# A change to a kernel

A Trainium2 kernel in raw Bass. Each change is traced through the code before it is run; then its result is given, and at the end why.

## The inputs

From the reference program:

~~~python
kernel_name = 'mk_cond_resid_d4_seqx_r4_8e9143'
~~~

The reference program's inputs, by name, type and shape:

~~~text
x: float32 [16, 256, 256]
itok_B_0_7: int32 [16]
condB_zX: float32 [16]
condB_zY: float32 [16]
condB_zR: float32 [16]
fside_BxSxS_0: float32 [16, 256, 256]
itok_B_18_1004: int32 [16]
itok_B_0_2: int32 [16]
L0_cond_weight: float32 [8, 256, 256]
L0_cond_bias: float32 [8, 256]
L2_cond_Wq: float32 [256, 256]
L2_cond_bq: float32 [256]
L2_cond_Wk: float32 [256, 256]
L2_cond_bk: float32 [256]
L2_cond_Wv: float32 [256, 256]
L2_cond_bv: float32 [256]
L2_cond_Wo: float32 [256, 256]
L2_cond_bo: float32 [256]
L2_cond_b_prev: float32 [1, 1, 256]
L2_cond_b_self: float32 [1, 1, 256]
L3_cond_wi: float32 [5, 256, 1024]
L3_cond_wo: float32 [5, 1024, 256]
L3_cond_swi: float32 [2, 256, 1024]
L3_cond_swo: float32 [2, 1024, 256]
L3_cond_g1: float32 [768, 256]
L3_cond_g2: float32 [256, 3]
~~~

## The kernel

This version passes the check below. Parts that the changes do not touch are left out, as marked.

~~~python
from contextlib import ExitStack
import numpy as np
import concourse.bass as bass
from concourse import mybir
ALU = mybir.AluOpType
ACT = mybir.ActivationFunctionType
F32 = mybir.dt.float32
F32R = mybir.dt.float32r
BF16 = mybir.dt.bfloat16
F16 = mybir.dt.float16
I32 = mybir.dt.int32
AX_X = mybir.AxisListType.X
P = 128
B = 16
S = 256
D = 256
C = D // P
H = 16
DH = D // H
SCALE = 1.0 / DH ** 0.5
HALF = H // 2
F = 1024
FC = F // P
NE = 3
CHOSEN = 2
STEPS = 4
LSTEPS = NE * STEPS
VW = 3 * DH + 1
ROWS_MAX = 3 * DH + 1
# ... lines 30 to 54 stand in the diff
def in_turn(i, names=BODY):
    for name in names:
# ... lines 57 to 67 stand in the diff
        return
    eng.wait_ge(sem, value)
def build(nc, x, side, seq_len, subject, label, z, w0, b0, wqkvo, vecs, wi, wo, swi, swo,
          g1, g2, consts, iota, out):
    with ExitStack() as ctx:
        def sb(name, shape, dt=F32):
            return ctx.enter_context(nc.sbuf_tensor(name, shape, dt))
        def bank(name):
            return ctx.enter_context(nc.psum_tensor(name, [P, 512], F32))
        def sem(name):
            return ctx.enter_context(nc.semaphore(name))
        exp_hi = sb("exp_hi", [P, NE, 2 * C * F], F32R)
        exp_lo = sb("exp_lo", [P, NE, 2 * C * F], F32R)
# ... lines 81 to 83 left out
        gate1 = sb("gate1", [P, NE * C, D])
        gate2 = sb("gate2", [P, C, 3])
        ident = sb("ident", [P, P])
        head_ones = sb("head_ones", [P, C * H])
        lap_mats = sb("lap_mats", [P, 4 * P], F32R)
        vec = sb("vec", [P, C, NVEC])
        ebias = sb("ebias", [P, 3, C])
# ... lines 91 to 95 left out
        x_nat = sb("x_nat", [P, C, D])
        s_nat = sb("s_nat", [P, C, D])
        w0_nat = sb("w0_nat", [P, C, D])
# ... lines 99 to 109 stand in the diff
        s_lo = sb("s_lo", [P, C, S], F32R)
        p_hi = sb("p_hi", [P, C, S], F32R)
# ... lines 112 to 119 stand in the diff
        x3_lo = sb("x3_lo", [P, C, S], F32R)
        q_rows = sb("q_rows", [P, HALF, S], F32R)
        k_rows = sb("k_rows", [P, HALF, S], F32R)
        v_self = sb("v_self", [P, C, D])
        v_cols = sb("v_cols", [P, C, H, VW], BF16)
        s_self = sb("s_self", [P, C, H])
        s_max = sb("s_max", [P, C, H])
        d_self = sb("d_self", [P, C, H])
        p_self = sb("p_self", [P, C, H])
        max_rows = sb("max_rows", [H, 2, S], F32R)
        mask_rows = max_rows[:, 0, :]
        prob = sb("prob", [P, NPROB, 2 * S])
        prob_hi = sb("prob_hi", [P, NPROB, 2 * S], F16)
        prob_lo = sb("prob_lo", [P, NPROB, 2 * S], F16)
        den = sb("den", [P, C, H])
        hid_hi = sb("hid_hi", [P, 2, 2 * S], F32R)
        hid_lo = sb("hid_lo", [P, 2, 2 * S], F32R)
        e_out = sb("e_out", [P, NE, C, S])
        gate_h = sb("gate_h", [P, C, P])
        gate_s = sb("gate_s", [P, 12])
        out_nat = sb("out_nat", [P, C, D])
        mask_dram = nc.dram_tensor("mask_scratch", (B, S), F32R, kind="Internal").ap()
        front_bank = [bank("front0"), bank("front1")]
        pv_bank = [bank("pv0"), bank("pv1")]
        hid_bank = [bank("hid0"), bank("hid1")]
        out_bank = [bank("out0"), bank("out1")]
# ... lines 146 to 155 left out
        small_in = sem("small_in")
        raw_in = sem("raw_in")
        filled = sem("filled")
# ... lines 159 to 165 stand in the diff
        k_placed = sem("k_placed")
        mask_placed = sem("mask_placed")
        max_placed = sem("max_placed")
# ... lines 169 to 176 left out
        pv_done = sem("pv_done")
# ... lines 178 to 183 left out
        wo_done = sem("wo_done")
# ... lines 185 to 191 left out
        e_out_done = sem("e_out_done")
        gate_done = sem("gate_done")
        gate_relu = sem("gate_relu")
# ... lines 195 to 200 stand in the diff
        early_link = sem("early_link")
        attention_link = sem("attention_link")
        wo_link = sem("wo_link")
        rest_link = sem("rest_link")
        def front_psum(name):
            return front_bank[USE[name] % 2]
        def chunked(t):
            return t[:, :].rearrange("p (c t) -> p c t", c=C)
        def wait_filled(eng, i, name):
            wait(eng, filled, NU, i, USE[name] + 1)
        def wait_freed_dve(eng, i, name):
            wait(eng, freed_dve, len(DVE_ORDER), i, DVE_ORDER.index(name) + 1)
# ... lines 213 to 219 stand in the diff
        def expert_w(part, e):
            w_in = part[:, e, 0:C * F].rearrange("p (k f) -> p k f", k=C)
# ... lines 222 to 225 left out
        def _(sp):
# ... lines 227 to 234 left out
            def load_small(b, who):
                sp.dma_start(b0_sb[:, :], b0[bass.ds(who, 1)].rearrange("o p c -> (o p) c")).then_inc(small_in, 16)
                sp.dma_start(z_sb[:, :], z[bass.ds(b, 1)].to_broadcast([P, 3])).then_inc(small_in, 16)
# ... lines 238 to 240 left out
            def load_wo(kind):
                sp.dma_start(raw[:, :].rearrange("p (f d) -> p f d", d=D),
                             wo[bass.ds(kind, 1)].rearrange("o (f p) d -> p (o f) d", p=P)).then_inc(raw_in, 16)
# ... lines 244 to 250 left out
            def place(rows, part, first_row, done):
                for e in range(2):
                    sp.dma_start(rows[64 * e + first_row:64 * e + first_row + DH, :, :].bitcast(F32),
                                 part[64 * e:64 * e + 64, :, :].bitcast(F32)).then_inc(done, 16)
            def stage(name, i):
                first = isinstance(i, int) and i == 0
                if name == "xT":
                    nxt = (i + 1) % B
                    wait_filled(sp, i, "xT")
# ... lines 260 to 263 left out
                elif name == "wT":
                    who = chooser(subject_sb, (i + 1) % B, w0.shape[0])
                    wait_filled(sp, i, "wT")
                    load_w0(who)
                elif name == "sT":
                    wait_filled(sp, i, "sT")
# ... lines 270 to 273 left out
                elif name == "q":
                    wait(sp, hi_done, NHI, i, HI_OF["q"])
                    place(q_rows, p_hi, 0, q_placed)
                    place(q_rows, p_hi, 2 * DH, q_placed)
                elif name == "lap":
                    wait_freed_dve(sp, i, "q")
                    place(q_rows, p_lo, DH, q_placed)
# ... lines 281 to 283 left out
                    if first:
                        sp.wait_ge(w_split, 2)
# ... lines 286 to 295 stand in the diff
                elif name == "mT":
                    wait_freed_dve(sp, i, "mT")
# ... lines 298 to 305 left out
                elif name == "wo_load":
                    kind = chooser(label_sb, i, wo.shape[0])
                    wait(sp, w_split, PARTS, i, 5)
                    load_wo(kind)
                elif name == "out1":
# ... lines 311 to 323 left out
            sp.dma_start(vec[:, :, :], vecs).then_inc(consts_in, 16)
            sp.dma_start(e_out[:, 0, :, :].rearrange("p c t -> p (c t)"), consts[:, P:5 * P]).then_inc(consts_in, 16)
            sp.dma_start(head_ones[:, :], consts[:, 5 * P:5 * P + C * H]).then_inc(consts_in, 16)
            sp.dma_start(iota_sb[:, :], iota).then_inc(consts_in, 16)
            sp.dma_start(len_sb[:, :], seq_len).then_inc(consts_in, 16)
            sp.dma_start(gate1[:, :, :], g1.rearrange("(k p) f -> p k f", p=P)).then_inc(consts_in, 16)
            sp.dma_start(gate2[:, :, :], g2.rearrange("(k p) f -> p k f", p=P)).then_inc(consts_in, 16)
# ... lines 331 to 349 left out
            sp.wait_ge(small_in, 32 * (B + 1))
            sp.wait_ge(stored, 16 * (B + 1))
        @block.tensor
        def _(pe):
# ... lines 354 to 357 left out
            def linear(n):
                return (lin_hi[:, n, :].rearrange("p (k f) -> p k f", k=C),
                        lin_lo[:, n, :].rearrange("p (k f) -> p k f", k=C))
            def feature_major(psum, w, a_hi, a_lo):
                for c in range(C):
                    for k in range(C):
                        last = product(psum[:, c * S:(c + 1) * S], w[0][:, k, c * P:(c + 1) * P],
                                       w[1][:, k, c * P:(c + 1) * P], a_hi[:, k, :], a_lo[:, k, :], k == 0, k == C - 1)
                return last
# ... lines 367 to 378 left out
            def open_bank(i, name):
                u, seq = USE[name] - 2, i
                if u < 0:
                    u, seq = u + NU, i - 1
                (wait_freed_act if USES[u] in ACT_FREES else wait_freed_dve)(pe, seq, USES[u])
                return front_bank[USE[name] % 2]
            def attend(i, h):
# ... lines 386 to 397 left out
                last.then_inc(pv_done, 1)
            def front(name, i):
# ... lines 400 to 413 left out
                elif name == "x1":
                    wait_freed_dve(pe, i, "wT")
                    last = feature_major(psum, (p_hi, p_lo), x_hi, x_lo)
                elif name == "ks":
                    wait_freed_dve(pe, i, "sT")
                    last = feature_major(psum, linear(1), s_hi, s_lo)
                elif name == "q":
                    last = feature_major(psum, linear(0), s_hi, s_lo)
                elif name == "lap":
# ... lines 423 to 429 left out
                        nc.tensor.matmul(acc, across, x_hi[:, 1 - c, :], start=False, stop=False)
                        last = nc.tensor.matmul(acc, across, x_lo[:, 1 - c, :], start=False, stop=True)
# ... lines 432 to 438 stand in the diff
                                                    head_ones[:, c * H:(c + 1) * H], start=(c == 0), stop=(c == C - 1))
                elif name == "kp":
                    wait(pe, x2_split, 1, i, 1)
                    last = feature_major(psum, linear(1), x_hi, x_lo)
                elif name == "vp":
                    last = token_major(psum, linear(2), x_hi, x_lo)
                elif name[0] == "S":
                    h = int(name[1:])
                    if h == 0:
                        wait(pe, q_placed, 16 * 6, i, 16 * 6)
                        wait(pe, k_placed, 16 * 6, i, 16 * 6)
                        wait(pe, mask_placed, 16, i, 16)
                    at, slot = 64 * (h // HALF), h % HALF
                    for t in range(C):
                        last = nc.tensor.matmul(psum[:, t * S:(t + 1) * S], q_rows[at:at + ROWS_MAX, slot, t * P:(t + 1) * P],
                                                k_rows[at:at + ROWS_MAX, slot, :], start=True, stop=True)
                elif name == "mT":
                    wait(pe, max_done, 1, i, 1)
                    for t in range(C):
                        last = nc.tensor.transpose(psum[0:H, t * P:(t + 1) * P], s_max[:, t, :], ident[:, :])
# ... lines 459 to 487 left out
            def project(s, j):
# ... lines 489 to 491 left out
                if s and s % STEPS == 0:
                    wait(pe, e_out_done, NE, j, e)
                for f in range(2):
                    n = 2 * (s % STEPS) + f
                    if e == CHOSEN and f == 0:
                        wait(pe, w_split, PARTS, j, 6 + s % STEPS)
                    for c in range(C):
                        last = product(out_bank[c][:, 0:S], hi[:, n, c * P:(c + 1) * P], lo[:, n, c * P:(c + 1) * P],
# ... lines 500 to 502 left out
            def rest(name, j):
                if name == "aT":
                    wait(pe, att_done, 1, j, 1)
# ... lines 506 to 528 stand in the diff
                    t = int(name[3])
                    if t == 0:
                        wait(pe, mixed, 1, j, 1)
                    wait(pe, hid_split, LSTEPS, j, LSTEPS - 1 + t)
                    for c in range(C):
                        last = nc.tensor.transpose(hid_bank[t][:, c * P:(c + 1) * P],
                                                   e_out[:, CHOSEN, c, t * P:(t + 1) * P], ident[:, :])
# ... lines 536 to 538 left out
            for c in range(C):
                for k in range(C):
                    at = k * D + c * P
                    nc.tensor.matmul(pv_bank[0][:, c:c + 1], raw[:, at:at + P], vec[:, k, B_SELF:B_SELF + 1],
                                     start=(k == 0), stop=(k == C - 1))
            for c in range(C):
                for k in range(C):
                    at = C * D + k * D + c * P
                    last = nc.tensor.matmul(pv_bank[0][:, 2 + 2 * c:4 + 2 * c], raw[:, at:at + P],
                                            vec[:, k, B_PREV:B_PREV + 2], start=(k == 0), stop=(k == C - 1))
# ... lines 549 to 556 left out
            for i in range(FIRST):
                for name, seq in in_turn(i):
                    stage(name, seq)
            with pe.Fori(FIRST, LAST) as i:
                for name, seq in in_turn(i):
                    stage(name, seq)
            for i in range(LAST, B + 2):
                for name, seq in in_turn(i):
                    stage(name, seq)
        @block.scalar
        def _(act):
            def round_hi(i, name, dst, bias=None):
                wait_filled(act, i, name)
                psum = chunked(front_psum(name))
                if bias is None:
                    last = nc.scalar.activation(dst[:, :, :], psum, ACT.Copy)
                else:
                    for c in range(C):
                        last = nc.scalar.activation(dst[:, c, :], psum[:, c, :], ACT.Identity, bias=bias[:, c:c + 1])
# ... lines 576 to 589 stand in the diff
                    for c in range(C):
                        last = nc.scalar.activation(ksT[:, c, :], psum[:, c, :], ACT.Identity, bias=ebias[:, 1, c:c + 1])
                    last.then_inc(freed_act, 1)
# ... lines 593 to 600 stand in the diff
                elif name == "vp":
                    wait_filled(act, i, name)
                    psum = chunked(front_psum(name))
                    for t in range(C):
                        last = nc.scalar.activation(v_cols[:, t, :, 0:DH], psum[:, t, :].rearrange("p (h d) -> p h d", d=DH), ACT.Copy)
                    last.then_inc(v_hi, 1)
                elif name == "mT":
                    wait(act, d_self_done, 1, i, 1)
                    nc.scalar.activation(p_self[:, :, :], d_self[:, :, :], ACT.Exp, scale=SCALE).then_inc(p_self_done, 1)
                elif name[0] == "E":
                    h = int(name[1:])
                    wait_filled(act, i, name)
# ... lines 613 to 622 stand in the diff
                nc.scalar.activation(exp_hi[:, CHOSEN, first:last], raw[:, at:at + last - first], ACT.Copy).then_inc(chosen_hi, 1)
            def keep_output(e, j):
                wait(act, step_done, LSTEPS, j, (e + 1) * STEPS)
                for c in range(C):
                    last = nc.scalar.activation(e_out[:, e, c, :], out_bank[c][:, 0:S], ACT.Copy)
                last.then_inc(e_out_done, 1)
# ... lines 629 to 637 stand in the diff
                elif name[:-1] == "wo_part":
                    n, size = int(name[-1]), C * F // STEPS
                    chosen_hi_part(C * F + n * size, C * F + (n + 1) * size, 2, j)
                elif name[0] == "H":
# ... lines 642 to 645 left out
                    nc.scalar.activation(hid_hi[:, s % 2, :], hid_bank[s % 2][:, :], ACT.Relu).then_inc(hid_hi_done, 1)
                elif name[0] == "P" and int(name[1:]) % STEPS == STEPS - 1:
                    keep_output(int(name[1:]) // STEPS, j)
# ... lines 649 to 654 stand in the diff
                    if t == 0:
                        wait(act, stored, 16, j, 16)
                    nc.scalar.activation(out_nat[:, t, :], hid_bank[t][:, 0:D], ACT.Copy).then_inc(out_copied, 1)
            act.wait_ge(consts_set, 4)
            act.wait_ge(rows_set, 3)
            def stage(name, seq):
                if name in USE:
                    front(name, seq)
                else:
                    rest(name, seq)
            for i in range(FIRST):
                for name, seq in in_turn(i):
                    stage(name, seq)
            with act.Fori(FIRST, LAST) as i:
                for name, seq in in_turn(i):
                    stage(name, seq)
            for i in range(LAST, B + 2):
                for name, seq in in_turn(i):
                    stage(name, seq)
        @block.vector
        def _(dve):
            link_sems = {"early": early_link, "attention": attention_link, "wo": wo_link, "rest": rest_link}
            linked = dict.fromkeys(LINKS, 0)
            def link(ins, stretch, seq):
                linked[stretch] += 1
                ins.then_inc(link_sems[stretch], 1)
                wait(dve, link_sems[stretch], LINKS[stretch], seq, linked[stretch])
            def lo_part(i, name, hi, lo, bias=None):
                wait(dve, hi_done, NHI, i, HI_OF[name])
                psum = chunked(front_psum(name))
                if bias is None:
                    return nc.vector.tensor_tensor(lo[:, :, :], psum, hi[:, :, :].bitcast(F32), ALU.subtract)
                for c in range(C):
                    last = nc.vector.scalar_tensor_tensor(lo[:, c, :], psum[:, c, :], bias[:, c:c + 1],
                                                          hi[:, c, :].bitcast(F32), ALU.add, ALU.subtract)
                return last
            def front(name, i):
                def linkf(ins):
                    link(ins, "early" if name in EARLY else "attention", i)
                def split(src, hi, lo):
                    linkf(nc.vector.tensor_copy(hi[:, :, :], src[:, :, :]))
                    return nc.vector.tensor_tensor(lo[:, :, :], src[:, :, :], hi[:, :, :].bitcast(F32), ALU.subtract)
                psum = chunked(front_psum(name)) if name in USE else None
                if name == "xT":
                    lo_part(i, name, x_hi, x_lo).then_inc(freed_dve, 1)
                elif name == "wT":
# ... lines 701 to 722 stand in the diff
                    nc.vector.scalar_tensor_tensor(react[:, :, :], psum, z_sb[:, 0:1], react[:, :, :],
                                                   ALU.mult, ALU.add).then_inc(freed_dve, 1)
# ... lines 725 to 744 stand in the diff
                        nc.vector.tensor_tensor(v_rest[:, t, :].rearrange("p (h d) -> p h d", d=DH), v, first, ALU.subtract)
                        last = nc.vector.tensor_tensor(second, v, first, ALU.subtract)
                    last.then_inc(freed_dve, 1)
                    for c in range(C):
                        nc.vector.tensor_scalar(x2b[:, c, :], react[:, c, :], vec[:, c, BO:BO + 1], None, ALU.add)
                elif name[0] == "S":
                    h = int(name[1:])
                    wait_filled(dve, i, name)
                    nc.vector.tensor_reduce(s_max[:, :, h:h + 1], psum, AX_X, ALU.max).then_inc(freed_dve, 1)
                    if h == H - 1:
# ... lines 755 to 757 left out
                        nc.vector.tensor_tensor(d_self[:, :, :], s_self[:, :, :], s_max[:, :, :], ALU.subtract
                                                ).then_inc(d_self_done, 1)
                elif name == "mT":
                    wait_filled(dve, i, name)
                    rows = front_psum(name)[0:H, 0:S]
# ... lines 763 to 771 stand in the diff
                    half = 0 if name == "E9" else 1
                    wait(dve, pv_done, H, i, HALF * (half + 1))
                    wait(dve, own_done, 1, i, 1)
                    heads = slice(HALF * half, HALF * (half + 1))
                    cols = slice(HALF * DH * half, HALF * DH * (half + 1))
                    for t in range(C):
                        sums = pv_bank[t][:, 0:HALF * VW].rearrange("p (h w) -> p h w", w=VW)
                        nc.vector.tensor_reduce(att[:, t, cols].rearrange("p (h d) -> p h d", d=DH),
                                                sums[:, :, 0:3 * DH].rearrange("p h (g d) -> p h d g", g=3), AX_X, ALU.add)
                        last = nc.vector.tensor_tensor(den[:, t, heads], sums[:, :, 3 * DH], p_self[:, t, heads], ALU.add)
                    last.then_inc(pv_freed, 1)
                    wait(dve, pv_freed, 2, i, half + 1)
                    nc.vector.tensor_tensor(att[:, :, cols], att[:, :, cols], v_self[:, :, cols], ALU.add)
                    linkf(nc.vector.reciprocal(den[:, :, heads], den[:, :, heads]))
                    for t in range(C):
                        by_head = att[:, t, cols].rearrange("p (h d) -> p h d", d=DH)
                        last = nc.vector.tensor_tensor(by_head, by_head, den[:, t, heads].unsqueeze(2).to_broadcast([P, HALF, DH]),
                                                       ALU.mult)
                    if half == 1:
                        last.then_inc(att_done, 1)
            def rest(name, j):
                def linke(ins):
                    link(ins, "wo" if name == "wo" else "rest", j)
                if name == "aT":
# ... lines 796 to 806 stand in the diff
                elif name[0] == "H":
                    s = int(name[1:])
# ... lines 809 to 835 stand in the diff
                        rest(name, seq)
                assert all(n in (0, LINKS[stretch]) for stretch, n in linked.items()), linked
# ... lines 838 to 840 left out
            nc.vector.tensor_tensor(lin_lo[:, :, :].rearrange("p n f -> p (n f)"), raw[:, :],
                                    lin_hi[:, :, :].rearrange("p n f -> p (n f)").bitcast(F32), ALU.subtract).then_inc(lin_split, 1)
            dve.wait_ge(consts_in, 16 * 10)
            nc.vector.tensor_copy(lap_mats[:, :], e_out[:, 0, :, :].rearrange("p c t -> p (c t)")).then_inc(consts_set, 1)
            nc.vector.tensor_copy(len_f[:, :], len_sb[:, :]).then_inc(consts_set, 1)
            dve.wait_ge(consts_set, 3)
            nc.vector.tensor_scalar(mask_rows, iota_sb[:, :], len_f[:, :], MASKED, ALU.is_ge, ALU.mult).then_inc(mask_set, 1)
            dve.wait_ge(bias_done, 1)
            nc.vector.tensor_tensor(ebias[:, 0, :], pv_bank[0][:, 0:2], vec[:, :, BQ], ALU.add)
            nc.vector.tensor_tensor(ebias[:, 1, :], pv_bank[0][:, 3:6:2], vec[:, :, BK], ALU.add)
            nc.vector.tensor_tensor(ebias[:, 2, :], pv_bank[0][:, 2:6:2], vec[:, :, BK], ALU.add).then_inc(consts_set, 1)
# ... lines 852 to 859 left out
        def _(pool):
            def split_shared(n):
# ... lines 862 to 865 left out
                nc.gpsimd.tensor_tensor(exp_lo[:, n // 2, cols], raw[:, :], exp_hi[:, n // 2, cols].bitcast(F32),
                                        ALU.subtract).then_inc(w_split, 1)
            def split_chosen(first, last, n, j):
                wait(pool, chosen_hi, PARTS, j, n)
                at = first % (C * F)
                nc.gpsimd.tensor_tensor(exp_lo[:, CHOSEN, first:last], raw[:, at:at + last - first],
                                        exp_hi[:, CHOSEN, first:last].bitcast(F32), ALU.subtract).then_inc(w_split, 1)
            def stage(name, i):
                first = isinstance(i, int) and i == 0
                if first and name in ("xT", "sT", "lap", "S0"):
                    split_shared(("xT", "sT", "lap", "S0").index(name))
                elif name == "wi_part":
                    split_chosen(0, C * F, 1, i)
# ... lines 879 to 884 stand in the diff
                        second, third = (v_cols[:, t, :, n * DH:(n + 1) * DH] for n in (1, 2))
                        last = nc.gpsimd.tensor_tensor(third, v_rest[:, t, :].rearrange("p (h d) -> p h d", d=DH), second, ALU.subtract)
                    last.then_inc(v_split, 1)
                elif name == "mT":
                    wait(pool, p_self_done, 1, i, 1)
# ... lines 890 to 896 stand in the diff
                                            ALU.subtract).then_inc(prob_split_pool, 1)
            nc.gpsimd.memset(q_rows[:, :, :].bitcast(F32), 1.0).then_inc(rows_set, 1)
            nc.gpsimd.memset(k_rows[:, :, :].bitcast(F32), 1.0).then_inc(rows_set, 1)
            nc.gpsimd.memset(v_cols[:, :, :, :], 1.0).then_inc(rows_set, 1)
            pool.wait_ge(rows_set, 3)
            for i in range(FIRST):
                for name, seq in in_turn(i):
                    stage(name, seq)
            with pool.Fori(FIRST, LAST) as i:
                for name, seq in in_turn(i):
                    stage(name, seq)
            for i in range(LAST, B + 2):
                for name, seq in in_turn(i):
                    stage(name, seq)
def kernel(**inputs):
    import concourse.bacc as bacc
    from concourse.bass_utils import run_bass_kernel_spmd as run
    a = {k: np.ascontiguousarray(v) for k, v in inputs.items()}
# ... lines 915 to 923 left out
    lap = np.zeros((D, D), np.float32)
    for m in range(D):
        lap[m, m] = -2.0
# ... lines 927 to 950 left out
~~~

## The check

Each version is built for the chip and then run in the instruction-level simulator with its race detector on. The run must end, and the outputs must be finite and agree with the reference within bounds. A version can fail by a data race, a semaphore race, a deadlock, NaN or inf, wrong values, a read of memory that it has not written, or a refusal by the build. The simulator fills memory that was never written with NaN and refuses most reads of bytes that still belong to an earlier tile.

## Change 1, to the kernel above

~~~diff
--- before.py
+++ after.py
@@ -30,25 +30,30 @@
 ROWS_EXP = ROWS_MAX + 2
 MASKED = -1.0e30
 EARLY = ["xT", "wT", "sT", "x1", "ks", "q", "lap", "vs"]
-ATTENTION = (["kp", "self", "vp"] + [f"S{h}" for h in range(H)] + ["mT"] + [f"E{h}" for h in range(H)])
+ATTENTION = (["kp", "vp", "self"] + [f"S{h}" for h in range(H)] + ["mT"] + [f"E{h}" for h in range(H)])
 USES = EARLY + ATTENTION
 USE = {name: n for n, name in enumerate(USES)}
 NU = len(USES)
 assert NU % 2 == 0
 ACT_FREES = {"ks", "vs"} | {f"E{h}" for h in range(H)}
 ACT_ORDER = [x for x in USES if x in ACT_FREES]
-def own_order(names):
-    return [x for name in names if name != "q" for x in ([name, "q"] if name == "lap" else [name])]
-DVE_ORDER = [x for x in own_order(USES) if x not in ACT_FREES]
+DVE_ORDER = [x for x in USES if x not in ACT_FREES and x != "q"]
+DVE_ORDER.insert(DVE_ORDER.index("lap") + 1, "q")
 HI_OF = {name: n + 1 for n, name in enumerate(["xT", "wT", "sT", "q", "kp"])}
 NHI = len(HI_OF)
-STEP = [("kp", ""), ("self", ""), ("vp", "H0 H1 P0"), ("S1", "H2 wo_part0"), ("S3", "P1 wo_part1"), ("S5", "H3 wo_part2"),
-        ("S7", "P2 wo_part3"), ("S9", "H4"), ("S11", "P3"), ("S13", "H5"), ("S15", "P4 H6"), ("mT", "P5 H7 P6"),
-        ("E1", "H8"), ("E3", "P7"), ("E5", "H9"), ("E7", "P8"), ("E9", "H10"), ("E11", "P9"), ("E13", "H11"), ("E15", "P10"),
-        ("pvend", ""), ("xT", "P11"), ("wT", ""), ("sT", "att gate"), ("x1", ""), ("ks", "wi_part logits"), ("q", "aT"),
-        ("lap", "mix"), ("vs", "wo wo_load out0 out1")]
+STEP = [("kp", ""), ("vp", "H0"), ("self", "H1 P0"), ("S1", "H2 wo_part0"), ("S3", "P1 wo_part1"), ("S5", "H3 wo_part2"),
+        ("S7", "P2 wo_part3"), ("S9", "H4"), ("S11", "P3"), ("S13", "H5"), ("S15", "P4 gate0 H6"), ("mT", "P5 H7 P6"),
+        ("E1", "H8"), ("E3", "P7"), ("E5", "H9"), ("E7", "P8 gate1"), ("E9", "H10"), ("E11", "P9"), ("E13", "H11"), ("E15", "P10"),
+        ("pvend", ""), ("xT", "P11"), ("wT", ""), ("sT", "att gate2"), ("x1", "aT"), ("ks", "logits"), ("q", "mix"),
+        ("lap", "wo"), ("vs", "wi_part wo_load out0 out1")]
+DVE_LATER = {"H2": "S2", "H3": "S6", "H4": "S10", "H5": "S14"}
 AFTER = {name: rest.split() for name, rest in STEP}
 BODY = [x for stage in ATTENTION + ["pvend"] + EARLY for x in [stage] + AFTER.get(stage, [])]
+DVE_BODY = [x for x in BODY if x != "q"]
+DVE_BODY.insert(DVE_BODY.index("lap") + 1, "q")
+for name, later in DVE_LATER.items():
+    DVE_BODY.remove(name)
+    DVE_BODY.insert(DVE_BODY.index(later) + 1, name)
 LAG = {x: 0 if x in EARLY else 1 if x in ATTENTION + ["pvend", "att", "aT", "wo", "wi_part", "wo_load"] else 2 for x in BODY}
 PARTS = 5
 FIRST, LAST = 2, B
@@ -57,11 +62,11 @@
         if not isinstance(i, int) or 0 <= i - LAG[name] < B:
             yield name, i - LAG[name]
 NPROB = 3
-DVE_LO = [h for h in range(H) if h % 2]
-N_LO_DVE = [sum(g in DVE_LO for g in range(h + 1)) for h in range(H)]
+DVE_PARTS = [h for h in range(H) if h % 2]
+N_LO_DVE = [sum(g in DVE_PARTS for g in range(h + 1)) for h in range(H)]
 N_LO_POOL = [h + 1 - N_LO_DVE[h] for h in range(H)]
 BQ, BK, BO, BV, B_PREV, B_SELF, NVEC = range(7)
-LINKS = {"early": 7, "attention": 3, "wo": 2, "rest": 6}
+LINKS = {"early": 5, "attention": 3 + H // 2, "wo": 2, "rest": 3}
 def wait(eng, sem, per_turn, turn, n):
     value = turn * per_turn + n
     if isinstance(value, int) and value <= 0:
@@ -99,11 +104,11 @@
         b0_sb = sb("b0_sb", [P, C])
         z_sb = sb("z_sb", [P, 3])
         z_neg = sb("z_neg", [P, 1])
-        z_one = sb("z_one", [P, 1])
+        z_mid = sb("z_mid", [P, 1])
         x1T = sb("x1T", [P, C, S])
         att = sb("att", [P, C, D])
-        att_hi = sb("att_hi", [P, C, S], F32R)
-        att_lo = sb("att_lo", [P, C, S], F32R)
+        ak_hi = sb("ak_hi", [P, C, S], F32R)
+        ak_lo = sb("ak_lo", [P, C, S], F32R)
         x_hi = sb("x_hi", [P, C, S], F32R)
         x_lo = sb("x_lo", [P, C, S], F32R)
         s_hi = sb("s_hi", [P, C, S], F32R)
@@ -112,8 +117,8 @@
         p_lo = sb("p_lo", [P, C, S], F32R)
         ksT = sb("ksT", [P, C, S])
         react = sb("react", [P, C, S])
-        lapy = sb("lapy", [P, C, S])
-        v_rest = lapy
+        beside = sb("beside", [P, C, S])
+        v_rest = beside
         x2b = sb("x2b", [P, C, S])
         x3T = sb("x3T", [P, C, S])
         x3_hi = sb("x3_hi", [P, C, S], F32R)
@@ -159,7 +164,13 @@
         freed_act = sem("freed_act")
         freed_dve = sem("freed_dve")
         hi_done = sem("hi_done")
+        xb_done = sem("xb_done")
+        z_set = sem("z_set")
         x1_split = sem("x1_split")
+        beside_done = sem("beside_done")
+        react_done = sem("react_done")
+        q_summed = sem("q_summed")
+        qk_done = sem("qk_done")
         x2_split = sem("x2_split")
         x3_split = sem("x3_split")
         q_placed = sem("q_placed")
@@ -195,6 +206,10 @@
         logits_done = sem("logits_done")
         logits_read = sem("logits_read")
         gate_exp = sem("gate_exp")
+        gate_set = sem("gate_set")
+        scaled = sem("scaled")
+        x3_read = sem("x3_read")
+        mix_link = sem("mix_link")
         mixed = sem("mixed")
         out_copied = sem("out_copied")
         stored = sem("stored")
@@ -213,7 +228,7 @@
         def wait_freed_act(eng, i, name):
             wait(eng, freed_act, len(ACT_ORDER), i, ACT_ORDER.index(name) + 1)
         def wait_prob_split(eng, i, h):
-            if h in DVE_LO:
+            if h in DVE_PARTS:
                 wait(eng, prob_split_dve, N_LO_DVE[-1], i, N_LO_DVE[h])
             elif h >= 0:
                 wait(eng, prob_split_pool, N_LO_POOL[-1], i, N_LO_POOL[h])
@@ -286,10 +301,10 @@
                         load_shared(2)
                 elif name == "kp":
                     wait(sp, hi_done, NHI, i, HI_OF["kp"])
-                    place(k_rows, p_hi, 0, k_placed)
-                    place(k_rows, p_hi, DH, k_placed)
+                    place(k_rows, ak_hi, 0, k_placed)
+                    place(k_rows, ak_hi, DH, k_placed)
                     wait_freed_dve(sp, i, "kp")
-                    place(k_rows, p_lo, 2 * DH, k_placed)
+                    place(k_rows, ak_lo, 2 * DH, k_placed)
                 elif name == "vp" and first:
                     sp.wait_ge(w_split, 3)
                     load_shared(3)
@@ -432,7 +447,7 @@
                 elif name == "vs":
                     last = token_major(psum, linear(2), s_hi, s_lo)
                 elif name == "self":
-                    wait_freed_dve(pe, i, "q")
+                    wait(pe, qk_done, 1, i, 1)
                     for t in range(C):
                         for c in range(C):
                             last = nc.tensor.matmul(psum[:, t * H:(t + 1) * H], ksT[:, c, t * P:(t + 1) * P],
@@ -506,23 +521,24 @@
                     transposed(pv_bank[0], att).then_inc(att_turned, 1)
                 elif name == "wo":
                     wait(pe, att_split, 1, j, 1)
-                    feature_major(pv_bank[1], linear(3), att_hi, att_lo).then_inc(wo_done, 1)
+                    feature_major(pv_bank[1], linear(3), ak_hi, ak_lo).then_inc(wo_done, 1)
                 elif name[0] == "H":
                     hidden(int(name[1:]), j)
                 elif name[0] == "P":
                     project(int(name[1:]), j)
-                elif name == "gate":
-                    wait(pe, e_out_done, NE, j, NE)
-                    for c in range(C):
-                        for n in range(NE * C):
-                            e = (CHOSEN, 0, 1)[n // C]
-                            last = nc.tensor.matmul(out_bank[0][:, c:c + 1], gate1[:, n, c * P:(c + 1) * P],
-                                                    e_out[:, e, n % C, 0:1], start=(n == 0), stop=(n == NE * C - 1))
-                    last.then_inc(gate_done, 1)
+                elif name[:-1] == "gate":
+                    e = int(name[-1])
+                    wait(pe, e_out_done, NE, j, e + 1)
+                    for c in range(C):
+                        for k in range(C):
+                            last = nc.tensor.matmul(out_bank[c][:, S:S + 1], gate1[:, (e + 1) % NE * C + k, c * P:(c + 1) * P],
+                                                    e_out[:, e, k, 0:1], start=(e == 0 and k == 0), stop=(e == NE - 1 and k == C - 1))
+                    if e == NE - 1:
+                        last.then_inc(gate_done, 1)
                 elif name == "logits":
                     wait(pe, gate_relu, 1, j, 1)
                     for c in range(C):
-                        last = nc.tensor.matmul(out_bank[1][:, 0:3], gate_h[:, c, :], gate2[:, c, :],
+                        last = nc.tensor.matmul(out_bank[0][:, 0:3], gate_h[:, c, :], gate2[:, c, :],
                                                 start=(c == 0), stop=(c == C - 1))
                     last.then_inc(logits_done, 1)
                 elif name in ("out0", "out1"):
@@ -576,14 +592,20 @@
                 last.then_inc(hi_done, 1)
             def front(name, i):
                 if name == "xT":
-                    wait_filled(act, i, name)
-                    nc.scalar.activation(x1T[:, :, :], chunked(front_psum(name)), ACT.Copy)
                     round_hi(i, name, x_hi)
+                    wait(act, small_in, 32, i, 32)
+                    psum = chunked(front_psum(name))
+                    for c in range(C):
+                        last = nc.scalar.activation(x1T[:, c, :], psum[:, c, :], ACT.Identity, bias=b0_sb[:, c:c + 1])
+                    last.then_inc(xb_done, 1)
                 elif name == "wT":
-                    wait(act, k_placed, 16 * 6, i - 1, 16 * 6)
                     round_hi(i, name, p_hi)
                 elif name == "sT":
                     round_hi(i, name, s_hi)
+                elif name == "x1":
+                    wait_freed_dve(act, i, name)
+                    nc.scalar.activation(react[:, :, :], x1T[:, :, :], ACT.Identity, bias=z_mid[:, :], scale=z_neg[:, :]
+                                         ).then_inc(react_done, 1)
                 elif name == "ks":
                     wait_filled(act, i, name)
                     psum = chunked(front_psum(name))
@@ -593,8 +615,7 @@
                 elif name == "q":
                     round_hi(i, name, p_hi, ebias[:, 0, :])
                 elif name == "kp":
-                    wait(act, q_placed, 16 * 6, i, 16 * 6)
-                    round_hi(i, name, p_hi, ebias[:, 2, :])
+                    round_hi(i, name, ak_hi, ebias[:, 2, :])
                 elif name == "vs":
                     wait_filled(act, i, name)
                     nc.scalar.activation(v_self[:, :, :], chunked(front_psum(name)), ACT.Copy).then_inc(freed_act, 1)
@@ -613,10 +634,12 @@
                     if h >= NPROB:
                         wait_prob_split(act, i, h - NPROB)
                     psum = front_psum(name)
-                    nc.scalar.activation(prob[:, h % NPROB, :], psum[:, :], ACT.Exp, scale=SCALE)
-                    if h >= NPROB:
-                        wait(act, pv_done, H, i, h - NPROB + 1)
-                    nc.scalar.activation(prob_hi[:, h % NPROB, :], psum[:, :], ACT.Exp, scale=SCALE).then_inc(freed_act, 1)
+                    last = nc.scalar.activation(prob[:, h % NPROB, :], psum[:, :], ACT.Exp, scale=SCALE)
+                    if h not in DVE_PARTS:
+                        if h >= NPROB:
+                            wait(act, pv_done, H, i, h - NPROB + 1)
+                        last = nc.scalar.activation(prob_hi[:, h % NPROB, :], psum[:, :], ACT.Exp, scale=SCALE)
+                    last.then_inc(freed_act, 1)
             def chosen_hi_part(first, last, loaded, j):
                 wait(act, raw_in, 32, j, 16 * (4 + loaded))
                 at = first % (C * F)
@@ -629,9 +652,10 @@
             def rest(name, j):
                 if name == "aT":
                     wait(act, att_turned, 1, j, 1)
+                    wait(act, k_placed, 16 * 6, j, 16 * 6)
                     psum = chunked(pv_bank[0])
                     for c in range(C):
-                        last = nc.scalar.activation(att_hi[:, c, :], psum[:, c, :], ACT.Identity, bias=vec[:, c, BV:BV + 1])
+                        last = nc.scalar.activation(ak_hi[:, c, :], psum[:, c, :], ACT.Identity, bias=vec[:, c, BV:BV + 1])
                     last.then_inc(att_hi_done, 1)
                 elif name == "wi_part":
                     chosen_hi_part(0, C * F, 1, j)
@@ -649,6 +673,11 @@
                 elif name == "logits":
                     wait(act, logits_read, 1, j, 1)
                     nc.scalar.activation(gate_s[:, 4:7], gate_s[:, 1:4], ACT.Exp).then_inc(gate_exp, 1)
+                elif name == "mix":
+                    wait(act, gate_set, 1, j, 1)
+                    for e in (CHOSEN, 0, 1):
+                        n = 9 + (e + 1) % NE
+                        nc.scalar.activation(e_out[:, e, :, :], e_out[:, e, :, :], ACT.Copy, scale=gate_s[:, n:n + 1]).then_inc(scaled, 1)
                 elif name in ("out0", "out1"):
                     t = int(name[3])
                     wait(act, hid_filled, LSTEPS + C, j, LSTEPS + t + 1)
@@ -701,22 +730,19 @@
                     lo_part(i, name, p_hi, p_lo).then_inc(freed_dve, 1)
                 elif name == "sT":
                     lo_part(i, name, s_hi, s_lo).then_inc(freed_dve, 1)
+                    wait(dve, small_in, 32, i, 32)
+                    nc.vector.tensor_scalar(z_neg[:, :], z_sb[:, 2:3], -1.0, None, ALU.mult)
+                    linkf(nc.vector.scalar_tensor_tensor(z_mid[:, :], z_sb[:, 1:2], -2.0, z_sb[:, 2:3], ALU.mult, ALU.add))
+                    nc.vector.tensor_scalar(z_mid[:, :], z_mid[:, :], 1.0, None, ALU.add)
                 elif name == "x1":
                     wait_filled(dve, i, name)
-                    wait(dve, small_in, 32, i, 32)
-                    nc.vector.tensor_scalar(z_neg[:, :], z_sb[:, 2:3], -1.0, None, ALU.mult)
-                    nc.vector.tensor_scalar(z_one[:, :], z_sb[:, 2:3], 1.0, None, ALU.add)
-                    nc.vector.scalar_tensor_tensor(x1T[:, 0, :], psum[:, 0, :], b0_sb[:, 0:1], x1T[:, 0, :], ALU.add, ALU.add)
-                    nc.vector.scalar_tensor_tensor(x1T[:, 1, :], psum[:, 1, :], b0_sb[:, 1:2], x1T[:, 1, :],
-                                                   ALU.add, ALU.add).then_inc(freed_dve, 1)
+                    nc.vector.tensor_tensor(x1T[:, :, :], psum, x1T[:, :, :], ALU.add).then_inc(freed_dve, 1)
                     wait_freed_dve(dve, i, name)
                     split(x1T, x_hi, x_lo).then_inc(x1_split, 1)
-                    nc.vector.tensor_tensor(lapy[:, :, 1:S - 1], x1T[:, :, 0:S - 2], x1T[:, :, 2:S], ALU.add)
-                    linkf(nc.vector.tensor_scalar(lapy[:, :, 0:S:S - 1], x1T[:, :, 1:S - 1:S - 3], 2.0, None, ALU.mult))
-                    linkf(nc.vector.scalar_tensor_tensor(lapy[:, :, :], x1T[:, :, :], -2.0, lapy[:, :, :], ALU.mult, ALU.add))
-                    linkf(nc.vector.tensor_scalar(react[:, :, :], x1T[:, :, :], z_neg[:, :], z_one[:, :], ALU.mult, ALU.add))
+                    wait(dve, react_done, 1, i, 1)
                     linkf(nc.vector.tensor_tensor(react[:, :, :], react[:, :, :], x1T[:, :, :], ALU.mult))
-                    linkf(nc.vector.scalar_tensor_tensor(react[:, :, :], lapy[:, :, :], z_sb[:, 1:2], react[:, :, :],
+                    wait(dve, beside_done, 1, i, 1)
+                    linkf(nc.vector.scalar_tensor_tensor(react[:, :, :], beside[:, :, :], z_sb[:, 1:2], react[:, :, :],
                                                          ALU.mult, ALU.add))
                 elif name == "lap":
                     wait_filled(dve, i, name)
@@ -725,20 +751,16 @@
                     wait_freed_dve(dve, i, name)
                     split(react, x_hi, x_lo).then_inc(x2_split, 1)
                 elif name == "q":
-                    lo_part(i, name, p_hi, p_lo, ebias[:, 0, :])
-                    wait_freed_act(dve, i, "ks")
-                    for c in range(C):
-                        last = nc.vector.scalar_tensor_tensor(ksT[:, c, :], psum[:, c, :], ebias[:, 0, c:c + 1],
-                                                              ksT[:, c, :], ALU.add, ALU.mult)
-                    last.then_inc(freed_dve, 1)
+                    lo_part(i, name, p_hi, p_lo, ebias[:, 0, :]).then_inc(freed_dve, 1)
                 elif name == "self":
                     wait_filled(dve, i, name)
                     nc.vector.tensor_copy(s_self[:, :, :], front_psum(name)[:, 0:C * H].rearrange("p (t h) -> p t h", h=H)
                                           ).then_inc(freed_dve, 1)
                 elif name == "kp":
-                    lo_part(i, name, p_hi, p_lo, ebias[:, 2, :]).then_inc(freed_dve, 1)
+                    lo_part(i, name, ak_hi, ak_lo, ebias[:, 2, :]).then_inc(freed_dve, 1)
                 elif name == "vp":
                     wait(dve, v_hi, 1, i, 1)
+                    wait(dve, qk_done, 1, i, 1)
                     for t in range(C):
                         v = psum[:, t, :].rearrange("p (h d) -> p h d", d=DH)
                         first, second = (v_cols[:, t, :, n * DH:(n + 1) * DH] for n in range(2))
@@ -763,9 +785,12 @@
                     linkf(nc.vector.tensor_scalar(max_rows[:, 0, :], rows, -1.0, None, ALU.mult))
                     nc.vector.scalar_tensor_tensor(max_rows[:, 1, :], rows, -1.0, max_rows[:, 0, :].bitcast(F32),
                                                    ALU.mult, ALU.subtract).then_inc(freed_dve, 1)
-                if name[0] == "E" and int(name[1:]) in DVE_LO:
+                if name[0] == "E" and int(name[1:]) in DVE_PARTS:
                     h = int(name[1:])
                     wait_freed_act(dve, i, name)
+                    if h >= NPROB:
+                        wait(dve, pv_done, H, i, h - NPROB + 1)
+                    linkf(nc.vector.tensor_copy(prob_hi[:, h % NPROB, :], prob[:, h % NPROB, :]))
                     nc.vector.tensor_tensor(prob_lo[:, h % NPROB, :], prob[:, h % NPROB, :], prob_hi[:, h % NPROB, :],
                                             ALU.subtract).then_inc(prob_split_dve, 1)
                 if name in ("E9", "att"):
@@ -796,11 +821,12 @@
                     wait(dve, att_hi_done, 1, j, 1)
                     psum = chunked(pv_bank[0])
                     for c in range(C):
-                        last = nc.vector.scalar_tensor_tensor(att_lo[:, c, :], psum[:, c, :], vec[:, c, BV:BV + 1],
-                                                              att_hi[:, c, :].bitcast(F32), ALU.add, ALU.subtract)
+                        last = nc.vector.scalar_tensor_tensor(ak_lo[:, c, :], psum[:, c, :], vec[:, c, BV:BV + 1],
+                                                              ak_hi[:, c, :].bitcast(F32), ALU.add, ALU.subtract)
                     last.then_inc(att_split, 1)
                 elif name == "wo":
                     wait(dve, wo_done, 1, j, 1)
+                    wait(dve, x3_read, 1, j, 0)
                     linke(nc.vector.tensor_tensor(x3T[:, :, :], chunked(pv_bank[1]), x2b[:, :, :], ALU.add))
                     linke(nc.vector.tensor_copy(x3_hi[:, :, :], x3T[:, :, :]))
                     nc.vector.tensor_tensor(x3_lo[:, :, :], x3T[:, :, :], x3_hi[:, :, :].bitcast(F32), ALU.subtract).then_inc(x3_split, 1)
@@ -809,27 +835,24 @@
                     wait(dve, hid_hi_done, LSTEPS, j, s + 1)
                     nc.vector.scalar_tensor_tensor(hid_lo[:, s % 2, :], hid_bank[s % 2][:, :], 0.0,
                                                    hid_hi[:, s % 2, :].bitcast(F32), ALU.max, ALU.subtract).then_inc(hid_split, 1)
-                elif name == "gate":
+                elif name == "gate2":
                     wait(dve, gate_done, 1, j, 1)
-                    nc.vector.tensor_scalar(gate_h[:, :, :], out_bank[0][:, 0:C].unsqueeze(2).to_broadcast([P, C, P]), 0.0, None,
-                                            ALU.max).then_inc(gate_relu, 1)
+                    for c in range(C):
+                        last = nc.vector.tensor_scalar(gate_h[:, c, :], out_bank[c][:, S:S + 1].to_broadcast([P, P]), 0.0, None, ALU.max)
+                    last.then_inc(gate_relu, 1)
                 elif name == "logits":
                     wait(dve, logits_done, 1, j, 1)
-                    linke(nc.vector.tensor_reduce(gate_s[:, 0:1], out_bank[1][:, 0:3], AX_X, ALU.max))
-                    nc.vector.tensor_scalar(gate_s[:, 1:4], out_bank[1][:, 0:3], gate_s[:, 0:1], None, ALU.subtract
+                    linke(nc.vector.tensor_reduce(gate_s[:, 0:1], out_bank[0][:, 0:3], AX_X, ALU.max))
+                    nc.vector.tensor_scalar(gate_s[:, 1:4], out_bank[0][:, 0:3], gate_s[:, 0:1], None, ALU.subtract
                                             ).then_inc(logits_read, 1)
                 elif name == "mix":
                     wait(dve, gate_exp, 1, j, 1)
                     linke(nc.vector.tensor_reduce(gate_s[:, 7:8], gate_s[:, 4:7], AX_X, ALU.add))
                     linke(nc.vector.reciprocal(gate_s[:, 8:9], gate_s[:, 7:8]))
-                    linke(nc.vector.tensor_scalar(gate_s[:, 9:12], gate_s[:, 4:7], gate_s[:, 8:9], None, ALU.mult))
-                    y = e_out[:, CHOSEN, :, :]
-                    linke(nc.vector.scalar_tensor_tensor(y, y, gate_s[:, 9:10], x3T[:, :, :], ALU.mult, ALU.add))
-                    linke(nc.vector.scalar_tensor_tensor(y, e_out[:, 0, :, :], gate_s[:, 10:11], y, ALU.mult, ALU.add))
-                    nc.vector.scalar_tensor_tensor(y, e_out[:, 1, :, :], gate_s[:, 11:12], y, ALU.mult, ALU.add).then_inc(mixed, 1)
+                    nc.vector.tensor_scalar(gate_s[:, 9:12], gate_s[:, 4:7], gate_s[:, 8:9], None, ALU.mult).then_inc(gate_set, 1)
             def turn(i):
                 linked.update(dict.fromkeys(LINKS, 0))
-                for name, seq in in_turn(i, own_order(BODY)):
+                for name, seq in in_turn(i, DVE_BODY):
                     if name in USE or name in ("pvend", "att"):
                         front(name, seq)
                     else:
@@ -879,6 +902,26 @@
                 elif name[:-1] == "wo_part":
                     n, size = int(name[-1]), C * F // STEPS
                     split_chosen(C * F + n * size, C * F + (n + 1) * size, 2 + n, i)
+                elif name == "x1":
+                    wait_freed_dve(pool, i, "x1")
+                    nc.gpsimd.tensor_tensor(beside[:, :, 1:S - 1], x1T[:, :, 0:S - 2], x1T[:, :, 2:S], ALU.add)
+                    ends = x1T[:, :, 1:S - 1:S - 3]
+                    nc.gpsimd.tensor_tensor(beside[:, :, 0:S:S - 1], ends, ends, ALU.add).then_inc(beside_done, 1)
+                elif name == "vs":
+                    wait_freed_dve(pool, i, "q")
+                    nc.gpsimd.tensor_tensor(beside[:, :, :], p_hi[:, :, :].bitcast(F32), p_lo[:, :, :].bitcast(F32), ALU.add
+                                            ).then_inc(q_summed, 1)
+                    wait_freed_act(pool, i, "ks")
+                    wait(pool, q_summed, 1, i, 1)
+                    nc.gpsimd.tensor_tensor(ksT[:, :, :], ksT[:, :, :], beside[:, :, :], ALU.mult).then_inc(qk_done, 1)
+                elif name == "mix":
+                    y = e_out[:, CHOSEN, :, :]
+                    wait(pool, scaled, NE, i, 1)
+                    nc.gpsimd.tensor_tensor(y, y, x3T[:, :, :], ALU.add).then_inc(x3_read, 1)
+                    for n in range(2):
+                        wait(pool, scaled, NE, i, 2 + n)
+                        wait(pool, x3_read if n == 0 else mix_link, 1, i, 1)
+                        nc.gpsimd.tensor_tensor(y, y, e_out[:, n, :, :], ALU.add).then_inc((mix_link, mixed)[n], 1)
                 elif name == "vp":
                     wait_freed_dve(pool, i, "vp")
                     for t in range(C):
@@ -890,7 +933,7 @@
                     own = v_self[:, :, :].rearrange("p t (h d) -> p (t h) d", d=DH)
                     nc.gpsimd.tensor_tensor(own, own, p_self[:, :, :].rearrange("p t h -> p (t h)").unsqueeze(2).to_broadcast([P, C * H, DH]),
                                             ALU.mult).then_inc(own_done, 1)
-                elif name[0] == "E" and int(name[1:]) not in DVE_LO:
+                elif name[0] == "E" and int(name[1:]) not in DVE_PARTS:
                     h = int(name[1:])
                     wait_freed_act(pool, i, name)
                     nc.gpsimd.tensor_tensor(prob_lo[:, h % NPROB, :], prob[:, h % NPROB, :], prob_hi[:, h % NPROB, :],
~~~

### Trace

1. Hunks in order.
   - Tables: `ATTENTION` swaps `vp` and `self`. `DVE_ORDER` and `DVE_BODY` still put `q` after `lap`, and H2 to H5 move later on the vector queue. `gate` splits into gate0, gate1 and gate2. `LINKS` becomes 5, 11, 2, 3.
   - Buffers: `z_one` becomes `z_mid`; `att_hi`/`att_lo` become `ak_hi`/`ak_lo`, shared with kp; `lapy` becomes `beside`, aliased by `v_rest`.
   - Semaphores: `xb_done`, `z_set`, `beside_done`, `react_done`, `q_summed`, `qk_done`, `gate_set`, `scaled`, `x3_read`, `mix_link`.
   - SP: kp is placed from `ak_*`.
   - PE: `self` waits `qk_done`; `wo` reads `ak_*`; gates accumulate in column S of each `out_bank`; logits use `out_bank[0]`.
   - ACT: xT rounds first, then writes `x1T` with bias; `react` is added; odd heads skip `prob_hi`; e_out is scaled at mix.
   - DVE: the x1 arithmetic shrinks; odd heads copy `prob_hi`; mix only makes weights.
   - Pool: `beside`, q times k, and the mix sums are added.

2. Link counts. Early: sT gives 1, the x1 split 1, the two x1 react operations 2, the lap split 1, total 5. Attention: mT 1, reciprocals 2, odd heads 8, total 11. Rest: logits 1, mix 2, total 3. These equal `LINKS`, so the assertion on `linked` holds.

3. `z_mid`. `linkf` follows the first `z_mid` write, so the in-place `+ 1.0` is ordered. ACT reads `z_mid` and `z_neg` after `wait_freed_dve(act, i, name)` for x1, and x1's subtract-free add follows both on the FIFO vector queue. The next write at sT of i+1 follows DVE's wait on `react_done` in turn i. Closed.

4. Is `x1T` complete before DVE adds to it? ACT writes it in xT, then performs the wT and sT `round_hi`. DVE's sT `lo_part` waits `hi_done` at 5i+3, raised by ACT after both `x1T` activations. ScalarE is strict FIFO, and DVE's x1 comes after sT. This data dependency is covered, although nothing waits on `xb_done` for it.

5. Is the xT PSUM bank still held while ACT reads it the second time? Formerly ACT copied `x1T` out first and then called `round_hi`, so `hi_done` came after all ACT reads of the bank. Now the order is `round_hi(i, name, x_hi)`, which raises `hi_done`; then `wait(act, small_in, 32, i, 32)`; then two Identity activations from `front_psum("xT")`; then `last.then_inc(xb_done, 1)`.
   For i=0: USE[xT]=0, so the bank is `front_bank[0]`. ACT raises `hi_done` to 1 and has yet to read columns 0:256 and 256:512 for `x1T`.

6. Who waits on `xb_done`? The semaphore is new, so every use must stand among added lines. The added lines contain its declaration and the one increment. No wait names it.

7. What then frees the bank? DVE's xT is unchanged: `lo_part(i, name, x_hi, x_lo).then_inc(freed_dve, 1)`, and `lo_part` waits only `hi_done` at 5i+1. So `freed_dve` for xT can rise with ACT still before, or inside, its `x1T` reads. The next user of bank 0 is sT, USE 2. In `open_bank`, u = 2 - 2 = 0, `USES[0]` is xT, not in `ACT_FREES`, so PE waits `wait_freed_dve` for xT. That is 1 for i=0, and one per DVE turn later in the middle and last trips.

8. Could PE be ordered behind ACT some other way? Between xT and sT, PE issues P11 and wT. P11 belongs to an earlier sequence and depends on `hid_split`, which depends on ACT's H11 rounding, placed at E13, before xT. The wT bank is `front_bank[1]`, freed by the last use of the previous turn. ACT's `keep_output` for P11 follows ACT's xT, but its increment `e_out_done` is waited in gate2, placed after sT on PE. The hidden lines of the sT front cannot name `xb_done`. Nothing printed orders ACT's second read before PE's sT transposes into the same bank. In addition ACT stops on `small_in`, so PE may be released while ACT has not begun.

9. The DVE side of the same bank. After `hi_done` reaches 5i+1, DVE's `lo_part` reads all of `front_bank[0]` while ACT's `x1T` activations read it. The Trainium skill (PSUM page) states that two engines on one bank and quadrant collide, reads against reads included. That pair is also unordered, on every sequence.

10. `ak_*` reuse. kp writes `ak_hi` at turn i; aT overwrites it. ACT's aT waits `k_placed` at 96(j+1), so the placements have landed. The following kp rounding comes after aT on ACT and overwrites `ak_hi` that PE's `wo` read; aT belongs to sequence j with lag 1, and kp has lag 1 at the next turn. PE's kp bank is filled after `wo` on PE in program order, so ACT's `wait_filled` closes it.

11. Gate columns. gate0 stands after P4 and has `start=(e == 0 and k == 0)`. P4 to P7 accumulate e=1 in columns 0:S of the same banks. By the skill's PSUM page `first_mm` clears the bits of the whole 2 KiB bank, so P5 could overwrite P4's partial sum, and P8's start could clear gate0's bit. The start flags of `project` are left out. This is a possible wrong value.

12. mix. `scaled` is raised three times, for CHOSEN, 0, 1, and Pool waits 3i+1, 3i+2, 3i+3 in that order. `x3_read` and `mix_link` order the in-place sums. DVE's `wo` waits `x3_read` at j, covering the previous sequence's read of `x3T`. Closed.

13. Odd heads. DVE waits `pv_done` at h-2 before copying `prob_hi`, then links the copy before the subtract; `wait_prob_split` lets PE and ACT see both. Closed.

14. Weighing. The `x1T` read of the xT bank is unordered against DVE's read and PE's sT write from the first sequence on, on every schedule. The gate-column bit clearing would show only later, since the gates have lag 2. A data race on the front PSUM bank is therefore forecast to be reported first.

Verdict before the run: it fails with a data race (chance of passing: 4 in 100).

### Result

The version failed with a data race.

~~~text
PsumBankConflict: PSUM bank conflict (core 0): DVE READ(front0) and the earlier Activation READ(front0) both use PSUM bank 0, partitions 0-31, and nothing orders them: the earlier instruction is Activation instruction #3 and engine DVE is only synchronized with Activation instructions through #1.
Prior Instruction I-2849 : ACT Activation out=[dt.float32@x1T_set+256:[[512, 128], [1, 256]]] in=[dt.float32@front0_set+256:[[512, 128], [1, 256]], dt.float32@b0_sb_set+1:[[2, 128], [1, 1]], 1, 0] func=ActivationFunctionType.Identity  update:S[xb_done]++1
Current Instruction I-3495 : DVE TensorTensor wait:S[hi_done]>=1 out=[dt.float32r@x_lo_set:[[512, 128], [1, 512]]] in=[dt.float32@front0_set:[[512, 128], [1, 512]], dt.float32@x_hi_set:[[512, 128], [1, 512]]] op=AluOpType.subtract  update:S[freed_dve]++1
~~~

## Trying a fix

Steps 6 and 9 found this: I-3495 waits only `hi_done`>=1, ordering DVE behind Activation #1, while #3 (I-2849) still reads `front0`. DVE's xT must wait `xb_done`, which also makes `freed_dve` safe for sT. Step 11's gate starts inside open `project` groups also need mending.

~~~diff
--- before.py
+++ after.py
@@ -43,6 +43,6 @@
 NHI = len(HI_OF)
 STEP = [("kp", ""), ("vp", "H0"), ("self", "H1 P0"), ("S1", "H2 wo_part0"), ("S3", "P1 wo_part1"), ("S5", "H3 wo_part2"),
-        ("S7", "P2 wo_part3"), ("S9", "H4"), ("S11", "P3"), ("S13", "H5"), ("S15", "P4 gate0 H6"), ("mT", "P5 H7 P6"),
-        ("E1", "H8"), ("E3", "P7"), ("E5", "H9"), ("E7", "P8 gate1"), ("E9", "H10"), ("E11", "P9"), ("E13", "H11"), ("E15", "P10"),
+        ("S7", "P2 wo_part3"), ("S9", "H4"), ("S11", "P3"), ("S13", "H5"), ("S15", "P4 H6"), ("mT", "P5 H7 P6"),
+        ("E1", "H8"), ("E3", "P7"), ("E5", "H9"), ("E7", "P8"), ("E9", "H10"), ("E11", "P9"), ("E13", "H11"), ("E15", "P10"),
         ("pvend", ""), ("xT", "P11"), ("wT", ""), ("sT", "att gate2"), ("x1", "aT"), ("ks", "logits"), ("q", "mix"),
         ("lap", "wo"), ("vs", "wi_part wo_load out0 out1")]
@@ -527,13 +527,12 @@
                 elif name[0] == "P":
                     project(int(name[1:]), j)
-                elif name[:-1] == "gate":
-                    e = int(name[-1])
-                    wait(pe, e_out_done, NE, j, e + 1)
-                    for c in range(C):
-                        for k in range(C):
+                elif name == "gate2":
+                    wait(pe, e_out_done, NE, j, NE)
+                    for c in range(C):
+                        for n in range(NE * C):
+                            e, k = divmod(n, C)
                             last = nc.tensor.matmul(out_bank[c][:, S:S + 1], gate1[:, (e + 1) % NE * C + k, c * P:(c + 1) * P],
-                                                    e_out[:, e, k, 0:1], start=(e == 0 and k == 0), stop=(e == NE - 1 and k == C - 1))
-                    if e == NE - 1:
-                        last.then_inc(gate_done, 1)
+                                                    e_out[:, e, k, 0:1], start=(n == 0), stop=(n == NE * C - 1))
+                    last.then_inc(gate_done, 1)
                 elif name == "logits":
                     wait(pe, gate_relu, 1, j, 1)
@@ -726,4 +725,5 @@
                 psum = chunked(front_psum(name)) if name in USE else None
                 if name == "xT":
+                    wait(dve, xb_done, 1, i, 1)
                     lo_part(i, name, x_hi, x_lo).then_inc(freed_dve, 1)
                 elif name == "wT":
~~~

`xb_done` rises once per sequence after both Identity reads, so target i+1 orders DVE's read and, through `freed_dve`, PE's sT write. The added wait depends on `small_in`, already awaited by ACT; its SP load is left out, a small deadlock risk. The gate sums now run after P11 as one closed group per bank, so no start bit cuts another sum. The many other moved buffers remain the main risk of a hidden second fault. Chance of passing: 80 in 100.

The patched version passed the check.

The run confirms that the race is gone; the version was not run on a chip. The `xb_done` wait cures it, adding only the order that the bank needs. The gate hunks, not tested alone, give up the change's early gate pieces: all gate matmuls now follow P11. "Step 11's gate starts inside open `project` groups" rests on left-out start flags, though `keep_output` copies `out_bank` only once in four steps, so a `project` sum has to stay open from one step to the next. No run with only the `xb_done` wait added shows whether change 1's gates needed mending. Of the SP load behind `small_in`, `load_small` is printed; only its calls are left out.

## Why change 1 failed

The rule comes from the message and the Trainium skill's PSUM page: two engines may not use one bank and quadrant at once, reads against reads included. That page measured ScalarE reads with VectorE reads raising `PSUM_COLLISION`, with the colliding readers mostly getting wrong data.

Before the change the Copy into `x1T` stood ahead of `round_hi`, so `hi_done` covered both of ACT's reads.

The trace in hindsight. The forecast was right, and step 9 decided it, on steps 5 to 7. Step 7's "one per DVE turn later" is false: `wait` multiplies by `len(DVE_ORDER)`, 44 uses less 18 ACT-freed = 26, so the value is 26i+1. Step 13's "DVE waits `pv_done` at h-2" is false for h=1, where `if h >= NPROB` skips the wait. Step 8 rests partly on left-out `sT` lines; the result reports the read pair and leaves PE's write open. Step 11 rests on `project`'s hidden start flags.

To carry over. When a second PSUM read is moved after the instruction whose increment releases the bank, check that each use of that bank and quadrant by another engine, a read included, is ordered before or after that read; a new semaphore that nothing waits on orders nothing.
